# A change to a kernel

A Trainium2 kernel in Tile. Each change is traced through the code before it is run; then its result is given, and at the end why.

## The inputs

The reference program's inputs, by name, type and shape:

~~~text
x: float32 [4, 32, 128, 128]
L0_conv_norm1_w: float32 [1]
L0_conv_norm1_b: float32 [1]
L0_conv_Kcw: float32 [1, 32, 32, 17, 2]
L0_conv_Ksw: float32 [32, 1]
L0_conv_Qcw: float32 [1, 32, 32, 17, 2]
L0_conv_Qsw: float32 [32, 1]
L0_conv_Vcw: float32 [1, 32, 32, 17, 2]
L0_conv_Vsw: float32 [32, 1]
L0_conv_Pcw: float32 [32, 1, 64, 33, 2]
L0_conv_Psw: float32 [1, 32]
L0_conv_attn_w: float32 [1]
L0_conv_attn_b: float32 [1]
L0_conv_norm2_w: float32 [1]
L0_conv_norm2_b: float32 [1]
L0_conv_m0cw: float32 [1, 1, 64, 33, 2]
L0_conv_m0sw: float32 [1, 1]
L0_conv_m1cw: float32 [1, 1, 64, 33, 2]
L0_conv_m1sw: float32 [1, 1]
L0_conv_mon_w: float32 [1]
L0_conv_mon_b: float32 [1]
L1_attn_W1: float32 [256, 16]
L1_attn_b1: float32 [16]
L1_attn_w2: float32 [16, 1]
L1_attn_b2: float32 [1]
L1_ffn_router_w: float32 [128, 8]
L1_ffn_router_b: float32 [8]
L1_ffn_expert_w: float32 [8, 128, 128]
L1_ffn_expert_b: float32 [8, 128]
~~~

## The kernel

This version passes the check below. Parts that the changes do not touch are left out, as marked.

~~~python
import numpy as np
import concourse.bass as bass
import concourse.tile as tile
from concourse import mybir
from concourse.masks import make_identity
F32 = mybir.dt.float32
AF = mybir.ActivationFunctionType
ALU = mybir.AluOpType
AX = mybir.AxisListType
PSUM = bass.MemoryType.PSUM
P = 128
B, T, H, C = 4, 32, 128, 128
NH = 32
KX, KY = 64, 33
# ... lines 15 to 20 left out
NE = 8
IC = 1024
NB = IC // P
# ... lines 24 to 28 left out
def _constants():
# ... lines 30 to 34 left out
    rows = np.concatenate([c, -s, -c], 1)
# ... lines 36 to 48 left out
    twice_p = np.where(p[:, None] % 64 == 0, 1.0, 2.0)
    half = [(p[:, None] < 64).astype(np.float64), (p[:, None] >= 64).astype(np.float64)]
    rows_of = np.concatenate([twice_p * half[0], twice_p * half[1], *half], 1)
    same = (p[:, None] % 32 == np.arange(32)[None, :]).astype(np.float64)
    block = (p[:, None] // 32 == np.arange(4)[None, :]).astype(np.float64)
    eye = np.eye(32)
    comb = np.zeros((4, 32, 3, 32))
# ... lines 56 to 60 left out
    of_group = p[:, None] // 4 == np.arange(32)[None, :]
    by_p = np.concatenate(
        [rows, inv_rows, cols1, cols2, *mcol, same, block, twice_p, rows_of, comb.reshape(P, 96), halves, group, of_group / 4],
# ... lines 64 to 67 left out
KR = 64 + KY
NCONST = 192 + 128 + 2 * NX + 3 * KR + 32 + 4 + 1 + 4 + 96 + 64 + P + 32
NM = KX * KY
NK = 13
def _signs():
    groups = []
    a = 0
    for m in GROUP_SIZES:
        s = np.zeros((A + 1, 2**m), np.float32)
# ... lines 77 to 79 left out
        groups.append(s)
        a += m
    groups[0][A] = 1.0
    return np.concatenate(groups, 1)
def _inv_std(nc, small, out, var, eps, nhalf):
    n = out.shape[1]
# ... lines 86 to 98 stand in the diff
            eng = nc.sync if g % 16 == 0 else nc.scalar
            eng.dma_start(out=xt[:, g : g + GI], in_=x[b, g : g + GI].rearrange("t w c -> w t c"))
        return xt
    loaded = load(0)
    cst = const.tile([P, NCONST], F32, name="cst")
    nc.sync.dma_start(out=cst, in_=by_p)
    icols = const.tile([KR, 2, P], F32, name="icols")
    nc.sync.dma_start(out=icols, in_=inv_cols)
    icol, icol_m = icols[: 2 * KY, 0], icols[:, 1]
    at = [0]
    def columns(n):
        at[0] += n
        return cst[:, at[0] - n : at[0]]
    rows = columns(192)
    inv = columns(128)
    cols1, cols2 = columns(NX), columns(NX)
    mcol, mcol_re, mcol_im = columns(KR), columns(KR), columns(KR)
    same, block, twice, rows_of = columns(32), columns(4), columns(1), columns(4)
    comb, halves, group, of_group = columns(96), columns(64), columns(P), columns(32)
# ... lines 118 to 124 stand in the diff
    nc.vector.memset(one_of_8, 0.0)
    nc.vector.memset(one_of_8[:, 7:8], 1.0)
    ones = const.tile([P, P], F32, name="ones")
    nc.vector.memset(ones, 1.0)
    mre, mim, cross = [], [], []
    for n in range(2):
        w = const.tile([KR, 2, KX], F32, name=f"mw{n}")
        nc.vector.memset(w, 0.0)
        m = const.tile([KR, 2, KX], F32, name=f"mm{n}", tag="mm")
# ... lines 134 to 136 left out
        for r in (0, 64):
            for k in (slice(1, 32), slice(33, 64)):
# ... lines 139 to 143 left out
        wi = const.tile([KR, 2, KX], F32, name=f"mi{n}")
        nc.vector.tensor_scalar(wi[:, 0], w[:, 1], -1.0, None, ALU.mult)
        nc.vector.tensor_copy(wi[:, 1], w[:, 1])
        mre.append(w[:, 0])
        mim.append(wi)
    cross = const.tile([KR, KX], F32, name="cross")
    nc.vector.tensor_scalar(cross, mre[1], twice[:KR], None, ALU.mult)
    w_re = const.tile([P, KA, NH], F32, name="w_re")
    w_im = const.tile([P, KA, NH], F32, name="w_im")
    qk = const.tile([NH, NH], F32, name="qk")
    gb = const.tile([P, 2, 2, NM], F32, name="gb")
    hs = const.tile([NH, 4], F32, name="hs")
    nc.scalar.dma_start(out=hs, in_=heads)
    ks, qs, vs, psw = (hs[:, i : i + 1] for i in range(4))
    pv = const.tile([2 * NH, 1], F32, name="pv")
    nc.scalar.dma_start(out=pv[:NH], in_=heads[:, 2:3])
    nc.scalar.dma_start(out=pv[NH:], in_=heads[:, 2:3])
    psw2 = const.tile([2 * NH, 1], F32, name="psw2")
    nc.scalar.dma_start(out=psw2[:NH], in_=heads[:, 3:4])
    nc.scalar.dma_start(out=psw2[NH:], in_=heads[:, 3:4])
    nc.vector.tensor_mul(pv, pv, psw2)
    work = [
        tc.tile_pool(name="l0_grp", bufs=2),
# ... lines 167 to 181 stand in the diff
        out = per_image(name)
        if isinstance(b, float) or b.shape[1] == 1:
            nc.vector.tensor_scalar(out, a, b, None, op)
# ... lines 185 to 187 left out
    def inv_std(name, var, n=T):
        ve, r, t = (one(f"{name}{k}", n) for k in ("_ve", "", "_t"))
        nc.vector.tensor_scalar(ve, var, 1e-5, None, ALU.add)
        nc.scalar.activation(r, ve, AF.Ln)
        nc.scalar.activation(r, r, AF.Exp, scale=-0.5)
# ... lines 193 to 197 left out
    def stats(name, st):
        pk = small.tile([P, 2, T], F32, name="pk", tag="pk")
        sq = small.tile([P, T, 2], F32, name="pk_sq", tag="pk_sq")
        nc.vector.tensor_tensor(pk[:, 0], st[:, :, 1], st[:, :, 4], ALU.add)
        nc.vector.tensor_tensor(pk[:, 1], st[:, :, 2], st[:, :, 5], ALU.add)
        nc.vector.tensor_mul(sq, st[:, :, 1::3], st[:, :, 1::3])
# ... lines 204 to 207 left out
        m = ps.tile([P, 2, T], F32, name="m", tag="wide")
# ... lines 209 to 214 left out
    def forward(images, c1, c2, take, change=None):
        n = c1.shape[1]
        z = grp.tile([P, GI, 192], F32, name="z", tag="z")
# ... lines 218 to 224 left out
        for k in range(0, GI, 4):
            px = ps.tile([P, 4, n], F32, name="px", tag="b")
# ... lines 227 to 230 left out
    def forward_rows(images, take):
        z = grp.tile([P, GI, 2, KX], F32, name="zr", tag="z")
        for k in range(0, GI, 4):
            pz = ps.tile([P, 4, P], F32, name="pz4", tag="a")
            for j in range(4):
                nc.tensor.matmul(pz[:, j], images[k + j], rows[:, :P], start=True, stop=True)
            evacuate(z[:, k : k + 4].rearrange("p t r x -> p t (r x)"), pz)
            px = ps.tile([KR, 4, 2, KX], F32, name="px4", tag="b")
            four = slice(k, k + 4)
# ... lines 240 to 243 left out
    def inverse_rows(spec, take):
        for k in range(0, GI, 4):
            pv2 = ps.tile([P, 4, P], F32, name="pv4", tag="a")
            for j in range(4):
                nc.tensor.matmul(pv2[:, j], spec[:, k + j], icol_m, start=True, stop=True)
            v = grp.tile([P, 4, P], F32, name="vr", tag="v", bufs=3)
            evacuate(v, pv2)
            four = ps.tile([P, 4, C], F32, name="four4", tag="b")
            nc.tensor.matmul(four, inv, v, start=True, stop=True)
            take(k, four)
    def inverse(spec, take):
        for k in range(0, GI, 4):
            pv2 = ps.tile([2 * KY, 4, P], F32, name="pv2", tag="a")
            for j in range(4):
                nc.tensor.matmul(pv2[:, j], spec[:, k + j], inv, start=True, stop=True)
            v = grp.tile([2 * KY, 4, P], F32, name="v", tag="v", bufs=3)
            evacuate(v, pv2)
            four = ps.tile([P, 4, C], F32, name="four", tag="b")
# ... lines 262 to 270 stand in the diff
        nc.tensor.matmul(m, matrix, src, start=True, stop=True)
        return m
    def one(name, n=1):
        return small.tile([P, n], F32, name=name, tag=name)
    def image_sums(b, xt):
        rows8 = ps.tile([64, 4, C], F32, name="rows8", tag="wide")
        for g in GROUPS:
            xx2 = grp.tile([P, GI, C], F32, name="xx2", tag="pr", bufs=6)
            nc.scalar.activation(xx2, xt[:, g : g + GI], AF.Square)
            for h in range(2):
                m = g // 4 + h
                for k, src in enumerate((xt[:, 4 * m : 4 * m + 4], xx2[:, 4 * h : 4 * h + 4])):
# ... lines 283 to 289 left out
        ev = grp.tile([64, 4, C], F32, name="ev", tag="v", bufs=3)
        nc.scalar.copy(ev, rows8)
        s12 = ps.tile([P, 2, 512], F32, name="s12", tag="wide")[:, :, :T]
        for j in range(4):
            for k in range(2):
                r = slice(32 * k, 32 * k + 8)
                nc.tensor.matmul(s12[:, k, j::4], ev[r, j], ident[r, r], start=True, stop=True)
        sv = small.tile([P, 2, T], F32, name="sv", tag="pk_sq")
# ... lines 298 to 306 left out
        gr, _ = inv_std("gn_r", gv, 1)
        gs = one("gs")
        nc.vector.tensor_mul(gs, gm, gr)
        both = small.tile([P, 2, 32], F32, name="both", tag="both")
        nc.vector.tensor_scalar(both[:, 0], of_group, gr, None, ALU.mult)
        nc.vector.tensor_scalar(both[:, 1], of_group, gs, -1.0, ALU.mult, ALU.mult)
        by_group = small.tile([P, 2, 32], F32, name="by_group", tag="by_group")
        nc.vector.tensor_copy(by_group, sums("bg", ones, both))
        n = 1 + 2 * KY
        colg = small.tile([P, 2, n], F32, name="colg", tag="colg")
# ... lines 317 to 328 left out
        y12 = small.tile([P, 2, T], F32, name="y12", tag="pk")
# ... lines 330 to 339 left out
        nc.vector.tensor_tensor(yv, my[:, 1], yv, ALU.subtract)
        yr, _ = inv_std("n1_r", yv)
        ysc = scalars(ALU.mult, "n1_s", yr, par[:, N1W : N1W + 1])
# ... lines 343 to 349 stand in the diff
        out = []
        for ri in range(2):
            t = prep.tile([NH, KX, KA], F32, name=f"{name}_{ri}", tag=f"{tag}_{ri}")
            nc.gpsimd.memset(t, 0.0)
            nc.vector.tensor_copy(t[:, 0:16, :], raw[:, 0:16, :, ri])
            nc.vector.tensor_copy(t[:, 48:64, :], raw[:, 16:32, :, ri])
            c0 = prep.tile([NH, KX], F32, name=f"{name}_c0_{ri}", tag=f"c0_{ri}")
            nc.vector.tensor_copy(c0, t[:, :, 0])
            op = ALU.add if ri == 0 else ALU.subtract
            nc.vector.tensor_tensor(t[:, 1:, 0], c0[:, 1:], c0[:, :0:-1], op)
            nc.vector.tensor_scalar(t[:, 1:, 0], t[:, 1:, 0], 0.5, None, ALU.mult)
            if ri == 1:
                nc.vector.memset(t[:, 0:1, 0], 0.0)
            out.append(t)
# ... lines 364 to 368 left out
    t1 = prep.tile([NH, KX, KA], F32, name="t1")
    t2 = prep.tile([NH, KX, KA], F32, name="t2")
    wd = prep.tile([NH, KA, 2, KX], F32, name="wd", tag="wd")
    for part, (a, b, c, d, op) in enumerate(
# ... lines 373 to 376 left out
    ):
# ... lines 378 to 384 left out
        dst = (w_re, w_im)[part]
# ... lines 386 to 405 left out
    def spectra_of_images(b, xt, normed):
        _, colg, m128, ysc = normed
# ... lines 408 to 424 left out
        for part in range(2):
# ... lines 426 to 435 left out
    def value_weights():
# ... lines 437 to 442 left out
        for ri, (b, d, op) in enumerate(
            ((v_re, v_im, ALU.subtract), (v_im, v_re, ALU.add))
        ):
            g = prep.tile([NH, KX, KY], F32, name=f"g{ri}", tag="wd")
            nc.scalar.activation(g, pw[:, :, :, ri], AF.Copy, scale=vs)
# ... lines 448 to 451 left out
            nc.sync.dma_start(out=gd[ri], in_=g.rearrange("n x y -> n (x y)"))
            for k in range(2):
                nc.sync.dma_start(
                    out=gb[:, k, ri],
                    in_=gd[ri, 16 * k : 16 * k + 16].unsqueeze(0).to_broadcast([8, 16, NM]),
                )
    def attention_weights(b, front):
        xx, xm, _ = front
        xs = per_image("xs")
        nc.vector.tensor_copy(xs, xx[:, :, 0])
        xp = ps.tile([P, KA, T], F32, name="xp", tag="wide")
        for y0, n in ((0, 16), (16, 1)):
            nc.scalar.copy(xp[:, y0 : y0 + n], xm[:, y0 : y0 + n])
        tt = [P, T, T]
        so = ps.tile([T, T], F32, name="so", tag="wide")
        xh = per_image("xh")
        nc.vector.tensor_scalar(xh, xs, 0.5, None, ALU.mult)
        for yy in range(KA, 32):
            nc.tensor.matmul(so, xx[:, :, 1 + KY + yy], xx[:, :, 1 + KY + yy], start=yy == KA, stop=False)
        nc.tensor.matmul(so, xh, xs, start=False, stop=True)
        sod = grp.tile([T, T, T], F32, name="sod", tag="pr", bufs=6)
        nc.vector.tensor_tensor(
            sod,
            ident[:T, :T].unsqueeze(2).to_broadcast([T, T, T]),
            so.unsqueeze(1).to_broadcast([T, T, T]),
            ALU.mult,
        )
        sp = ps.tile([P, T, 16], F32, name="sp", tag="b")
        for yy in range(KA):
            xs_p = xp[:, yy].unsqueeze(2).to_broadcast(tt)
            xs_s = xm[:, yy].unsqueeze(2).to_broadcast(tt)
            pa = grp.tile(tt, F32, name="pa", tag="pr", bufs=6)
# ... lines 484 to 493 stand in the diff
                nc.tensor.matmul(
                    sp[32 * j : 32 * j + 32],
                    wt[:, yy],
                    pp[:, :, 16 * h : 16 * h + 16],
                    start=yy == 0,
                    stop=yy == KA - 1,
                )
        spt = grp.tile([P, T, 16], F32, name="spt", tag="v", bufs=3)
        nc.scalar.copy(spt, sp)
        nn = [2 * NH, T, 16]
        sc = ps.tile(nn, F32, name="sc", tag="wide")
# ... lines 505 to 519 left out
        ph = grp.tile(nn, F32, name="ph", tag="pr", bufs=6)
        mx = small.tile([2 * NH, 16], F32, name="mx", tag="mx")
        nc.vector.tensor_reduce(mx, sc.rearrange("n s t -> n t s"), AX.X, ALU.max)
        nc.vector.tensor_tensor(ph, sc, mx.unsqueeze(1).to_broadcast(nn), ALU.subtract)
        nc.scalar.activation(ph, ph, AF.Exp)
        sm = small.tile([2 * NH, 16], F32, name="sm", tag="mx")
        nc.vector.tensor_reduce(sm, ph.rearrange("n s t -> n t s"), AX.X, ALU.add)
        nc.vector.reciprocal(sm, sm)
        nc.vector.tensor_tensor(ph, ph, sm.unsqueeze(1).to_broadcast(nn), ALU.mult)
        prd = dram.tile([2, T, 16, T], F32, name=f"prd_{b}")
        pr = big.tile([P, 4, 2, T], F32, name=f"pr_{b}", tag="prob")
# ... lines 531 to 539 left out
            eng.dma_start(
                out=pr[:, :, k], in_=prd[k].rearrange("(i s) n t -> (s n) i t", i=4)
            )
# ... lines 543 to 554 stand in the diff
        if b + 1 < B:
            loaded = load(b + 1)
        ph, pr = weights
        cp = per_image("cp")
        sel = scalars(ALU.mult, "sel", same, ysc)
        for h in range(2):
            r = slice(32 * h, 32 * h + 32)
            cm = ps.tile([P, T, 16], F32, name="cm", tag="a")
            nc.tensor.matmul(cm, pv[r].to_broadcast([NH, P]), ph[r], start=True, stop=True)
            cd = grp.tile([P, T, 16], F32, name="cd", tag="v", bufs=3)
            nc.vector.tensor_tensor(cd, cm, sel.unsqueeze(2).to_broadcast([P, T, 16]), ALU.mult)
# ... lines 566 to 568 left out
        nc.vector.tensor_add(cp, cp, same)
        bd = small.tile([P, 4, T], F32, name="bd", tag="bd")
        nc.vector.tensor_tensor(
            bd,
            block.unsqueeze(2).to_broadcast([P, 4, T]),
            cp.unsqueeze(1).to_broadcast([P, 4, T]),
            ALU.mult,
        )
        q = big.tile([P, T, C], F32, name=f"q_{b}", tag="q")
        def skips(c0):
            px = ps.tile([P, 4, P], F32, name="pxt", tag="a")
            for k in range(4):
                for j in range(4):
                    nc.tensor.matmul(
                        px[32 * j : 32 * j + 32, k],
                        xt[:, :, c0 + 4 * k + j],
                        ident,
# ... lines 586 to 588 left out
            xq = grp.tile([P, 4, P], F32, name="xq", tag="v", bufs=3)
            for k in range(4):
                g = c0 // 4 + k
                nc.scalar.activation(
# ... lines 593 to 596 left out
                    scale=by_group[:, 0, g : g + 1],
                )
            sk = ps.tile([P, 16, T], F32, name="sk", tag="b")
# ... lines 600 to 603 left out
            nc.scalar.copy(q[:, :, c0 : c0 + 16], sk.rearrange("w c t -> w t c"))
        both = big.tile([P, 2, NM], F32, name=f"rs_{b}", tag="spec")
        rs = both[:, 0].rearrange("p (x y) -> p x y", y=KY)
        at_c = 0
        for x0 in range(0, KX, NK):
            nk = min(NK, KX - x0)
            m = nk * KY
            po = ps.tile([P, NK * KY], F32, name="po", tag="a")[:, :m]
            for i in range(4):
                xb = late.tile([P, 2, NK * KY], F32, name="xb", tag="xb")[:, :, :m]
                for r in range(2):
                    nc.sync.dma_start(
                        out=xb[:, r],
                        in_=xd[8 * i : 8 * i + 8, r, x0 : x0 + nk]
                        .rearrange("s x y -> s (x y)")
                        .unsqueeze(1)
                        .to_broadcast([8, 16, m]),
                    )
                xw = ps.tile([P, 2, 512], F32, name="xw", tag="wide")[:, :, :m]
                for r in range(2):
                    nc.scalar.copy(xw[:, r], xb[:, r])
                for k in range(2):
# ... lines 626 to 635 stand in the diff
                                po[32 * j : 32 * j + 32],
                                pr[:, i, k],
                                u[:, r],
# ... lines 639 to 644 left out
            nc.scalar.copy(rs[:, x0 : x0 + nk].rearrange("p x y -> p (x y)"), po)
        yf = both[:, 1].rearrange("p (t r y) -> p t r y", t=T, r=2)
        for y0 in range(0, KY, 8):
            n = min(8, KY - y0)
            py = ps.tile([P, 8, 2, T], F32, name="py", tag="b")
            for k in range(n):
                for part in range(2):
                    nc.tensor.matmul(
                        py[64 * part : 64 * part + 64, k],
                        rs[:, :, y0 + k],
                        comb[:, 32 * part : 32 * part + 64],
# ... lines 656 to 659 left out
        st = grp.tile([P, T, 6], F32, name="st", tag="st")
        for g in GROUPS:
            def add_p(k, four):
                i = slice(g + k, g + k + 4)
                nc.vector.tensor_tensor(q[:, i], q[:, i], four, ALU.add)
                for t in range(g + k, g + k + 4):
                    nc.vector.bn_stats(st[:, t], q[:, t])
            inverse(yf[:, g : g + GI].rearrange("p t r y -> p t (r y)"), add_p)
        qm, qv = stats("q", st)
        qr, _ = inv_std("q_r", qv)
# ... lines 670 to 672 left out
        r2, _ = inv_std("r2", va)
# ... lines 674 to 681 left out
        def spectra(layer, src):
            spec = big.tile([KR, T, 2, KX], F32, name="spec", tag="spec")
            sq = big.tile([KR, 2, T // 2, 2, KX], F32, name="sqs", tag="yq"[layer])
            shape = [KR, 4, 2, KX]
# ... lines 686 to 691 left out
            for g in GROUPS:
                def weighted(k, px):
                    i = slice(g + k, g + k + 4)
                    part = grp.tile(shape, F32, name="part", tag="part", bufs=2)
# ... lines 696 to 703 left out
        def weighed(name, sq, weights=None):
            s = small.tile([KR, T // 2], F32, name=f"{name}_s", tag=f"{name}_s")
            for k in range(0, T // 2, 8):
                part = sq[:, k : k + 8]
# ... lines 708 to 721 left out
            m = ps.tile([P, T], F32, name="ms", tag="wide")
            for h in range(2):
                k = h + (0 if weights is None else 2)
                by_row = rows_of[:KR, k : k + 1].to_broadcast([KR, P])
# ... lines 726 to 742 left out
        gl = big.tile([P, T, C], F32, name=f"g_{b}", tag="y")
        st = grp.tile([P, T, 6], F32, name="st", tag="st")
        for g in GROUPS:
            def gelu(k, four):
                for j in range(4):
# ... lines 748 to 751 left out
                    nc.scalar.activation(
                        gl[:, t],
                        gl[:, t],
                        AF.Gelu,
                        bias=hb[:, t : t + 1],
                        scale=hs0[:, t : t + 1],
                    )
# ... lines 759 to 771 stand in the diff
        s1 = par[:, S1 : S1 + 1]
        nc.vector.tensor_mul(vc, vc, r1)
        nc.vector.tensor_scalar(vc, vc, s1, 2.0, ALU.mult, ALU.mult)
        nc.vector.tensor_mul(v1, v1, r1)
# ... lines 776 to 779 left out
        rm, _ = inv_std("rm", v1)
# ... lines 781 to 783 left out
        cq = scalars(ALU.mult, "cq", ra, qm)
        cg = scalars(ALU.mult, "cg", c2, glm)
        nc.vector.tensor_tensor(cq, cq, cg, ALU.add)
# ... lines 787 to 793 stand in the diff
                nc.scalar.activation(
                    gl[:, t],
                    gl[:, t],
                    AF.Identity,
                    bias=cq[:, t : t + 1],
                    scale=c2[:, t : t + 1],
                )
            nc.gpsimd.tensor_tensor(xr[:, i], xr[:, i], gl[:, i], ALU.add)
            def last(k, four):
                for j in range(4):
                    t = g + k + j
                    nc.vector.scalar_tensor_tensor(
                        xr[:, t], four[:, j], c3[:, t : t + 1], xr[:, t], ALU.mult, ALU.add
# ... lines 807 to 812 stand in the diff
    nc = tc.nc
    nblk = T
    pools = [
# ... lines 816 to 819 left out
        tc.tile_pool(name="l1_ps", bufs=1, space=PSUM),
    ]
    const, keys, work, small, ps = (p.__enter__() for p in pools)
    tc.keep_in_program_order(nc.scalar.preload_act_table_set("natural_log_exp_and_others"))
    ident = const.tile([P, P], F32, name="ident1")
    make_identity(nc, ident)
    par = const.tile([P, NSMALL], F32, name="par1")
    nc.sync.dma_start(out=par, in_=small_row.partition_broadcast(P))
    nhalf = const.tile([P, 1], F32, name="nhalf1")
    nc.vector.memset(nhalf, -0.5)
    wr = const.tile([P, NE], F32, name="wr")
    nc.sync.dma_start(out=wr, in_=router_w)
    we = const.tile([P, NE, C], F32, name="we")
    nc.scalar.dma_start(out=we, in_=expert_w.rearrange("e d c -> d e c"))
    later = const.tile([P, 2, P], F32, name="later")
    nc.gpsimd.memset(later, 1.0)
    nc.gpsimd.affine_select(
# ... lines 837 to 841 left out
        pattern=[[0, 2], [1, P]],
        channel_multiplier=-1,
    )
    rank = const.tile([P, NE], F32, name="rank")
    for e in range(NE):
        nc.vector.memset(rank[:, e : e + 1], float(NE - e))
    centre = const.tile([P, P + 1], F32, name="centre")
    nc.vector.tensor_scalar(centre[:, :P], ident, 1.0 / C, None, ALU.subtract)
    nc.vector.memset(centre[:, P:], 1.0 / C)
    def misc(name):
        return ps.tile([P, 512], F32, name=name, tag="m")
# ... lines 853 to 897 left out
    def norm_pieces(src, dst, nb, beside=True):
        st = small.tile([P, NB, 6], F32, name="st", tag="ln_st", bufs=3)
        mv = small.tile([P, NB, 2], F32, name="mv", tag="ln_mv", bufs=3)
        r = small.tile([P, NB], F32, name="r", tag="ln_r", bufs=3)
        mr = small.tile([P, NB], F32, name="mr", tag="ln_mr", bufs=3)
        engine = nc.gpsimd if beside else nc.vector
# ... lines 904 to 909 left out
        def scale():
# ... lines 911 to 921 left out
        after = [(NONE, 0.6, 0.0, lambda k=k: aggregate(k)) for k in range(0, nb, 4)]
# ... lines 923 to 956 left out
        sums, after = norm_pieces(xc, own_kx, NB, beside)
# ... lines 958 to 962 left out
    def finish(b, i0, nb, att):
# ... lines 964 to 966 left out
        def stat(tag):
            return small.tile([P, NB], F32, name=tag, tag=tag)[:, :nb]
# ... lines 969 to 986 left out
        hot1, hot2, wgt = (
            small.tile([P, NB, NE], F32, name=n, tag=n)[:, :nb] for n in ("hot1", "hot2", "wgt")
        )
        top1, top2, vm, w1 = (stat(n) for n in ("top1", "top2", "vm", "w1"))
        at = {}
# ... lines 992 to 998 left out
        def first():
# ... lines 1000 to 1035 left out
        sums, after = norm_pieces(xc, x2, nb)
# ... lines 1037 to 1061 left out
    live = {}
    def begin(c, beside=True):
        b, i0 = chunks[c]
        if i0 == 0:
            own = (keys.tile([P, nblk, C], F32, name=f"kx_{b}", tag="kx"),) + tuple(
                keys.tile([P, nblk * P], F32, name=f"{n}_{b}", tag=n) for n in ("ke", "kf")
            )
        else:
            own = state[c - 1][0]
        qs, norm, pieces = prepare(b, i0, own, beside)
        state[c] = (own, qs)
        return norm, pieces
    def operands(u, part):
        c, h, _, _, parts = units[u]
# ... lines 1076 to 1082 left out
    def products(u):
        todo = []
# ... lines 1085 to 1097 left out
        for o, _, _, k, q in sorted(todo, key=lambda t: (t[1] > 0, t[2])):
            nc.tensor.matmul(o, k, q, start=True, stop=True)
    def attend(u):
        c, h, _, is_last, parts = units[u]
# ... lines 1102 to 1125 left out
    norm_1, todo = begin(1, beside=False)
# ... lines 1127 to 1129 left out
    end, ended, ending, keeper = first_unit[1] - 1, [], [], []
    with tc.manual_schedule():
        for u in range(len(units) + 4):
            products(u)
            if u < len(units):
                lo = units[u][2]
# ... lines 1136 to 1139 left out
            if 0 <= u - 1 < len(units):
                v = u - 1
                lo = units[v][2]
# ... lines 1143 to 1149 left out
            if u < len(units):
                lo = units[u][2]
                r = live[u, "r"]
                nc.scalar.activation(r[:, :, lo:], r[:, :, lo:], AF.Exp, scale=-1.0)
            if 0 <= u - 2 < len(units):
                c, h, lo, _, parts = units[u - 2]
                e = live[u - 2, "e"]
                nc.scalar.activation(e[:, lo:], e[:, lo:], AF.Exp)
                if parts[0][0] >= chunks[c][1] + h * QB:
                    own = e[:, lo : lo + len(parts) * P].rearrange("p (k c) -> p k c", c=P)
                    nc.gpsimd.tensor_tensor(own, own, later[:, : len(parts)], ALU.mult)
            if 0 <= u - 4 < len(units):
                attend(u - 4)
                c, h, _, is_last, _ = units[u - 4]
# ... lines 1164 to 1168 left out
            if starts and u >= starts[0][0] and not todo:
                _, c, end = starts.pop(0)
                todo = sum(begin(c), [])
# ... lines 1172 to 1174 left out
            queues = sorted(ended, key=lambda p: len(p) <= 2 * NB)
            queues.insert(0 if hurry else 2, todo)
            pe, dve, pool = False, 0.0, 0.0
            for pieces in queues:
                while pieces:
                    kind, t_dve, t_pool, piece = pieces[0]
# ... lines 1181 to 1265 left out
~~~

## The check

Each version is built for the chip and then run in the instruction-level simulator with its race detector on. The run must end, and the outputs must be finite and agree with the reference within bounds. A version can fail by a data race, a semaphore race, a deadlock, NaN or inf, wrong values, a read of memory that it has not written, or a refusal by the build. The simulator fills memory that was never written with NaN and refuses most reads of bytes that still belong to an earlier tile. Tile gives a tile its slot at its first write; tiles of one tag take their slots in the order in which the code first writes them, while other ready work may be reordered; a deadlock over slots is found when the kernel is built.

## Change 1, to the kernel above

~~~diff
--- before.py
+++ after.py
@@ -86,13 +86,379 @@
     ve = small.tile([P, n], F32, name="ve", tag=f"ve{n}")
     nc.vector.tensor_scalar(ve, var, eps, None, ALU.add)
     nc.gpsimd.tensor_tensor(out, ve, nhalf.to_broadcast([P, n]), ALU.pow)
+def _rearranged(ids, pattern, sizes):
+    def groups(side):
+        out, inside = [], False
+        for tok in side.replace("(", " ( ").replace(")", " ) ").split():
+            if tok in "()":
+                inside = tok == "("
+                if inside:
+                    out.append([])
+            elif inside:
+                out[-1].append(tok)
+            else:
+                out.append([tok])
+        return out
+    left, right = (groups(side) for side in pattern.split("->"))
+    size = dict(sizes)
+    for names, n in zip(left, ids.shape):
+        known = int(np.prod([size[a] for a in names if a in size]))
+        for a in names:
+            if a not in size:
+                size[a] = n // known
+    flat = [a for names in left for a in names]
+    ids = ids.reshape([size[a] for a in flat])
+    ids = ids.transpose([flat.index(a) for names in right for a in names])
+    return ids.reshape([int(np.prod([size[a] for a in names])) for names in right])
+class _View:
+    def __init__(self, tile, part, ids, steps=()):
+        self.tile, self.part, self.ids, self.steps = tile, part, ids, steps
+    @property
+    def shape(self):
+        return [self.part[1] - self.part[0], *self.ids.shape]
+    def _view(self, ids, step, part=None):
+        return _View(self.tile, part or self.part, ids, self.steps + (step,))
+    def __getitem__(self, at):
+        if self.ids is None:
+            return self._view(None, ("__getitem__", (at,), {}))
+        rows, *rest = at if isinstance(at, tuple) else (at,)
+        lo, hi, _ = rows.indices(self.part[1] - self.part[0])
+        part = (self.part[0] + lo, self.part[0] + hi)
+        return self._view(self.ids[tuple(rest)], ("__getitem__", (at,), {}), part)
+    def rearrange(self, pattern, **sizes):
+        ids = self.ids
+        if ids is not None:
+            ids = _rearranged(ids[None], pattern, sizes)[0]
+        return self._view(ids, ("rearrange", (pattern,), sizes))
+    def unsqueeze(self, axis):
+        ids = self.ids if self.ids is None else np.expand_dims(self.ids, axis - 1)
+        return self._view(ids, ("unsqueeze", (axis,), {}))
+    def to_broadcast(self, shape):
+        ids = self.ids if self.ids is None else np.broadcast_to(self.ids, shape[1:])
+        return self._view(ids, ("to_broadcast", (shape,), {}))
+    def get(self):
+        v = self.tile.get()
+        for name, args, kw in self.steps:
+            v = getattr(v, name)(*args, **kw)
+        return v
+    def places(self):
+        if self.ids is None:
+            return np.zeros(1, int)
+        ids = self.ids[tuple(slice(None) if s else slice(0, 1) for s in self.ids.strides)]
+        return np.unique(ids // 512) if self.tile.space == "psum" else ids.ravel()
+    def rows(self):
+        return (0, P) if self.ids is None or self.tile.space == "psum" else self.part
+class _Tile:
+    def __init__(self, ring, space, n, make):
+        self.ring, self.space, self.make, self.real = ring, space, make, None
+        self.uses, self.readers, self.writer = [], [], np.full((4, n), -1)
+    def get(self):
+        if self.real is None:
+            self.real = self.make()
+        return self.real
+class _Ring:
+    def __init__(self, n):
+        self.n, self.free, self.held, self.queues = n, [0.0] * n, {}, {}
+    def allows(self, tile, first):
+        stage = tile.stage
+        if not self.free or self.queues[stage][0] is not tile:
+            return False
+        if stage == first or stage == min(s for s, q in self.queues.items() if q):
+            return True
+        others = sum(n for s, n in self.held.items() if s != first)
+        return others < (self.n if self.n < 3 else self.n // 2 + 1) - (self.n < 3)
+class _Pool:
+    def __init__(self, pool, space, bufs):
+        self.pool, self.space, self.bufs, self.rings = pool, space, bufs, {}
+    def tile(self, shape, dtype, name, tag=None, bufs=None):
+        ring = self.rings.setdefault(tag or name, _Ring(bufs or self.bufs))
+        kw = {k: v for k, v in (("tag", tag), ("bufs", bufs)) if v is not None}
+        def make():
+            return self.pool.tile(shape, dtype, name=name, **kw)
+        if self.space == "dram":
+            return _View(_Tile(ring, "dram", 1, make), (0, P), None)
+        ids = np.arange(int(np.prod(shape[1:]))).reshape(shape[1:])
+        n = -(-ids.size // 512) if self.space == "psum" else ids.size
+        return _View(_Tile(ring, self.space, n, make), (0, shape[0]), ids)
+class _Op:
+    def __init__(self, n, ways):
+        self.n, self.ways, self.deps, self.users = n, ways, {}, []
+        self.stage = 0
+        self.start = self.end = None
+class _Engine:
+    def __init__(self, work, name):
+        self.work, self.name = work, name
+    def __getattr__(self, op):
+        return lambda *args, **kw: self.work.either((self.name, op, args, kw))
+TABLES = {AF.Ln: "log", AF.Exp: "log", AF.Gelu: "gelu"}
+class Work:
+    ENGINES = ("tensor", "vector", "scalar", "gpsimd", "sync")
+    def __init__(self, tc):
+        self.tc, self.nc, self.ops, self.stage = tc, tc.nc, [], 0
+        for name in self.ENGINES:
+            setattr(self, name, _Engine(self, name))
+    def pool(self, pool, space="sbuf", bufs=1):
+        return _Pool(pool, space, bufs)
+    def either(self, *ways):
+        op = _Op(len(self.ops), ways)
+        op.stage = self.stage
+        self.ops.append(op)
+        out, ins = set(), {}
+        for _, name, args, kw in ways:
+            to = kw["out"] if "out" in kw else args[0]
+            for v in (*args, *kw.values()):
+                if isinstance(v, _View):
+                    ins[id(v)] = v
+            out.add(id(to))
+        kinds = {w[0] for w in ways}
+        for key, v in ins.items():
+            t, q = v.tile, slice(v.rows()[0] // 32, -(-v.rows()[1] // 32))
+            ids = v.places()
+            if not t.uses or t.uses[-1] is not op:
+                t.uses.append(op)
+            if t.uses[0] is not op:
+                op.deps.setdefault(t.uses[0], None)
+            before = np.unique(t.writer[q][:, ids])
+            for w in before[before >= 0]:
+                same = {k[0] for k in self.ops[w].ways} == kinds == {"tensor"}
+                self._after(op, self.ops[w], key not in out or not same)
+            if key in out:
+                hit = np.zeros(t.writer.shape, bool)
+                hit[q, ids] = True
+                left = []
+                for reader, rq, rids in t.readers:
+                    if reader is not op and hit[rq][:, rids].any():
+                        self._after(op, reader, False)
+                    if not hit[rq][:, rids].all():
+                        left.append((reader, rq, rids))
+                t.readers = left
+                t.writer[q, ids] = op.n
+            else:
+                t.readers.append((op, q, ids))
+        return op
+    @staticmethod
+    def _after(op, other, data):
+        if other is not op:
+            op.deps[other] = bool(op.deps.get(other)) or data
+    def give(self, op, way=0):
+        engine, name, args, kw = op.ways[way]
+        got = lambda v: v.get() if isinstance(v, _View) else v
+        f = getattr(getattr(self.nc, engine), name)
+        return f(*(got(v) for v in args), **{k: got(v) for k, v in kw.items()})
+    def flush(self):
+        tiles = {}
+        for op in self.ops:
+            ins = self.give(op, op.n % len(op.ways))
+            if op.ways[0][1] == "preload_act_table_set":
+                self.tc.keep_in_program_order(ins)
+            for t in self._tiles(op):
+                tiles[id(t)] = t
+        for t in tiles.values():
+            t.uses, t.readers = [], []
+            t.writer[:] = -1
+        self.ops = []
+    @staticmethod
+    def _tiles(op):
+        tiles = {}
+        for _, _, args, kw in op.ways:
+            for v in (*args, *kw.values()):
+                if isinstance(v, _View):
+                    tiles[id(v.tile)] = v.tile
+        return tiles.values()
+    @staticmethod
+    def _size(v):
+        return int(np.prod(v.shape[1:]))
+    def cost(self, way):
+        engine, name, args, kw = way
+        if name == "dma_start":
+            return 450.0 if engine == "sync" else 150.0, False
+        sb = lambda v: not isinstance(v, _View) or v.tile.space == "sbuf"
+        tensors = [v for v in (*args, *kw.values()) if hasattr(v, "shape")]
+        n = self._size(tensors[0])
+        ins = [v for v in tensors[1:] if self._size(v) > 1 or self._size(tensors[0]) == 1]
+        if engine == "scalar":
+            return (370.0 if "scale" in kw and hasattr(kw["scale"], "shape") else 200.0) + 0.834 * n, False
+        if engine == "gpsimd":
+            if name == "memset":
+                return 100.0 + 0.9 * n, False
+            return 170.0 + 2.15 * n, True
+        n = max(self._size(v) for v in tensors)
+        two = name in ("tensor_tensor", "tensor_mul", "tensor_add", "scalar_tensor_tensor")
+        if name == "memset":
+            return 60.0 + 0.5 * n, False
+        if name == "bn_stats":
+            return 280.0, False
+        if two:
+            full = [v for v in tensors[1:] if self._size(v) == self._size(tensors[0])]
+            locked = len(full) > 1 and all(sb(v) for v in full)
+        else:
+            locked = name in ("tensor_copy", "tensor_scalar") and all(sb(v) for v in tensors)
+            if locked:
+                return 120.0 + 0.55 * n, True
+        return 145.0 + (70.0 if name.startswith("scalar") else 0.0) + 1.04 * n, locked
+    def plan(self, rank):
+        ops = self.ops
+        for op in ops:
+            op.left = len(op.deps)
+            for d in op.deps:
+                d.users.append(op)
+            op.costs = [(0.0, False) if w[0] == "tensor" else self.cost(w) for w in op.ways]
+        rings, tiles = {}, {}
+        for op in ops:
+            op.new = None
+            for t in self._tiles(op):
+                if id(t) not in tiles:
+                    tiles[id(t)] = t
+                    t.todo = len(t.uses)
+                    rings[id(t.ring)] = t.ring
+                    t.stage = op.stage
+                    if t.real is not None:
+                        t.ring.free.pop()
+                        t.ring.held[t.stage] = t.ring.held.get(t.stage, 0) + 1
+                    else:
+                        op.new = t
+                        t.ring.queues.setdefault(t.stage, []).append(t)
+        todo = {}
+        for op in ops:
+            todo[op.stage] = todo.get(op.stage, 0) + 1
+        rank(ops)
+        ready = {e: [] for e in self.ENGINES}
+        free = dict.fromkeys(self.ENGINES, 0.0)
+        port = {"vector": 0.0, "gpsimd": 0.0}
+        pe = {"mode": None, "tiles": {}, "drain": 0.0}
+        table = ["log"]
+        order = []
+        def enter(op, at):
+            op.ready = at
+            for k, w in enumerate(op.ways):
+                ready[w[0]].append((op, k))
+        def ready_at(op):
+            at = 0.0
+            for d, data in op.deps.items():
+                if data is None or not data and [d.engine] == [w[0] for w in op.ways]:
+                    at = max(at, d.start)
+                else:
+                    at = max(at, d.end + 60.0)
+            return at
+        def begin(op, k):
+            e, name, args, kw = op.ways[k]
+            at = max(op.ready, free[e])
+            if op.new is not None:
+                if not op.new.ring.allows(op.new, min(todo)):
+                    return None
+                at = max(at, min(op.new.ring.free))
+            if e in port and (op.costs[k][1] or e == "gpsimd"):
+                at = max(at, port["gpsimd" if e == "vector" else "vector"])
+            return at
+        def run(op, k, at):
+            e, name, args, kw = op.ways[k]
+            op.engine, op.way = e, k
+            if op.new is not None:
+                ring = op.new.ring
+                ring.free.remove(min(ring.free))
+                ring.queues[op.stage].pop(0)
+                ring.held[op.stage] = ring.held.get(op.stage, 0) + 1
+            if e == "tensor":
+                out, st, mv = args[:3]
+                n, m = self._size(mv), self._size(st)
+                if name == "transpose":
+                    n, m = m, n
+                rows = st.part if isinstance(st, _View) else (0, st.shape[0])
+                cls = lambda x: 32 if x <= 32 else 64 if x <= 64 else P
+                mode = (cls(rows[1] - rows[0]), cls(m))
+                where = (rows[0] // 32, out.part[0] // 32)
+                if pe["mode"] != mode:
+                    at = max(at, pe["drain"]) + 100.0
+                    pe["mode"], pe["tiles"] = mode, {}
+                if mode == (P, P):
+                    at = max(at, pe["tiles"].get(0, 0.0))
+                    took = 2 * max(0.835 * n, 110.0 if m > 64 else 64.0)
+                    pe["tiles"][0] = at + took
+                    free[e] = at + took
+                else:
+                    at = max(at, pe["tiles"].get(where, 0.0))
+                    took = 2 * (max(0.835 * n, 60.0) + (105.0 if n > 200 else 63.0))
+                    pe["tiles"][where] = at + took
+                    free[e] = at + 14.0
+                pe["drain"] = max(pe["drain"], at + took)
+                op.start, op.end = at, at + took + 110.0
+            else:
+                took, locked = op.costs[k]
+                if e == "scalar" and len(args) > 2 and TABLES.get(args[2], table[0]) != table[0]:
+                    table[0] = TABLES[args[2]]
+                    at += 1283.0
+                op.start, op.end = at, at + took
+                free[e] = op.end
+                if e in port and (locked or e == "gpsimd"):
+                    port[e] = op.end
+                if name == "dma_start":
+                    v = next(v for v in (kw["out"], kw["in_"]) if isinstance(v, _View) and v.ids is not None)
+                    op.end = max(op.end, dma[0]) + 4.0 * self._size(v) * (v.part[1] - v.part[0]) / 190
+                    dma[0] = op.end
+                    op.end += 2000.0
+            order.append((op.start, len(order), op))
+            for e2 in {w[0] for w in op.ways}:
+                ready[e2] = [r for r in ready[e2] if r[0] is not op]
+            for t in self._tiles(op):
+                t.todo -= 1
+                if t.todo == 0:
+                    t.ring.held[t.stage] -= 1
+                    t.ring.free.append(max(u.end for u in t.uses) + 60.0)
+            todo[op.stage] -= 1
+            if not todo[op.stage]:
+                del todo[op.stage]
+            for u in op.users:
+                u.left -= 1
+                if u.left == 0:
+                    enter(u, ready_at(u))
+        dma = [0.0]
+        for op in ops:
+            if not op.left:
+                enter(op, 0.0)
+        for _ in ops:
+            best = None
+            for e in self.ENGINES:
+                soon = [(b, r) for r in ready[e] if (b := begin(*r)) is not None]
+                if not soon:
+                    continue
+                first = min(b for b, _ in soon)
+                b, r = min(
+                    (x for x in soon if x[0] <= first + 20.0), key=lambda x: (x[1][0].rank, x[0])
+                )
+                if best is None or b < best[0]:
+                    best = (b, r)
+            assert best is not None, "no operation can begin"
+            run(*best[1], best[0])
+        self.length = max(op.end for op in ops)
+        now = "log"
+        with self.tc.manual_schedule():
+            for _, _, op in sorted(order, key=lambda x: x[:2]):
+                args = op.ways[op.way][2]
+                if op.engine == "scalar" and len(args) > 2:
+                    want = TABLES.get(args[2], now)
+                    if want != now and want == "log":
+                        self.nc.scalar.preload_act_table_set("natural_log_exp_and_others")
+                    now = want
+                self.give(op, op.way)
+        self.ops = []
+def _to_end(ops):
+    for op in reversed(ops):
+        own = {"tensor": 300.0, "sync": 4000.0}.get(op.ways[0][0], op.costs[0][0])
+        op.path = own + 60.0 + max((u.path for u in op.users), default=0.0)
+        op.rank = -op.path
+def _as_given(ops):
+    for op in ops:
+        op.rank = op.n
 def layer0(
     tc, x, kcw, qcw, vcw, pcw, modes_w, modes_m, heads, small_row, by_p, inv_cols, dram, x1
 ):
-    nc = tc.nc
+    nc = Work(tc)
     pools = [tc.tile_pool(name="l0_const", bufs=1), tc.tile_pool(name="l0_ps", bufs=2, space=PSUM)]
     pools.append(tc.tile_pool(name="l0_x", bufs=2))
-    const, ps, images = (p.__enter__() for p in pools)
+    const, ps, images = (
+        nc.pool(p.__enter__(), *kind) for p, kind in zip(pools, ((), ("psum", 2), ("sbuf", 2)))
+    )
+    dram = nc.pool(dram, "dram")
     def load(b):
         xt = images.tile([P, T, C], F32, name=f"x_{b}", tag="x")
         for g in range(0, T, GI):
@@ -118,7 +484,7 @@
     par = const.tile([P, NSMALL], F32, name="par")
     nc.sync.dma_start(out=par, in_=small_row.partition_broadcast(P))
     ident = const.tile([P, P], F32, name="ident")
-    make_identity(nc, ident)
+    make_identity(tc.nc, ident.get())
     mean_w = const.tile([P, P], F32, name="mean_w")
     nc.vector.memset(mean_w, 0.5 / P)
     one_of_8 = const.tile([P, 39], F32, name="one_of_8")
@@ -167,15 +533,10 @@
         tc.tile_pool(name="l0_small", bufs=1),
         tc.tile_pool(name="l0_modes", bufs=1),
     ]
-    grp, small, modes = (p.__enter__() for p in work)
+    grp, small, modes = (nc.pool(p.__enter__(), "sbuf", n) for p, n in zip(work, (2, 1, 1)))
     pools += work
-    flip = [0]
     def evacuate(out, in_):
-        flip[0] = (flip[0] + 1) % 3
-        if flip[0]:
-            nc.scalar.copy(out, in_)
-        else:
-            nc.vector.tensor_copy(out, in_)
+        nc.either(("scalar", "copy", (out, in_), {}), ("vector", "tensor_copy", (out, in_), {}))
     def per_image(name):
         return small.tile([P, T], F32, name=name, tag=name)
     def scalars(op, name, a, b):
@@ -262,9 +623,7 @@
             for j in range(4):
                 nc.tensor.matmul(four[:, j], v[:, j], icol, start=True, stop=True)
             take(k, four)
-    def logarithms():
-        tc.keep_in_program_order(nc.scalar.preload_act_table_set("natural_log_exp_and_others"))
-    logarithms()
+    nc.scalar.preload_act_table_set("natural_log_exp_and_others")
     GROUPS = range(0, T, GI)
     def sums(name, matrix, src):
         m = ps.tile(list(src.shape), F32, name=name, tag="wide")
@@ -343,7 +702,7 @@
         return by_group, colg, m128, ysc
     normed = image_sums(0, loaded)
     prep_pool = tc.tile_pool(name="l0_prep", bufs=1)
-    prep = prep_pool.__enter__()
+    prep = nc.pool(prep_pool.__enter__())
     def padded(src, name, tag):
         raw = prep.tile([NH, 32, KA, 2], F32, name=f"{name}_raw", tag="raw", bufs=2)
         nc.sync.dma_start(out=raw, in_=src)
@@ -484,10 +843,10 @@
             pb = grp.tile(tt, F32, name="pb", tag="pr", bufs=6)
             for k, t in enumerate((pa, pb)):
                 other = xm[:, k * KA + yy].unsqueeze(1).to_broadcast(tt)
-                if k == 0 or yy % 3 == 2:
-                    nc.vector.tensor_tensor(t, xs_p, other, ALU.mult)
-                else:
-                    nc.gpsimd.tensor_tensor(t, xs_s, other, ALU.mult)
+                nc.either(
+                    ("vector", "tensor_tensor", (t, xs_p, other, ALU.mult), {}),
+                    ("gpsimd", "tensor_tensor", (t, xs_s, other, ALU.mult), {}),
+                )
             for j, (wt, pp, h) in enumerate(
                 (w, p, h) for w, p in ((w_re, pa), (w_im, pb)) for h in range(2)
             ):
@@ -543,12 +902,14 @@
         return ph, pr
     front = spectra_of_images(0, loaded, normed)
     value_weights()
+    nc.flush()
     prep_pool.__exit__(None, None, None)
     work = [tc.tile_pool(name="l0_big", bufs=1), tc.tile_pool(name="l0_xb", bufs=3)]
-    big, late = (p.__enter__() for p in work)
+    big, late = (nc.pool(p.__enter__(), "sbuf", n) for p, n in zip(work, (1, 3)))
     pools += work
     weights = attention_weights(0, front)
     for b in range(B):
+        nc.stage = 2 * b + 1
         xt = loaded
         by_group, _, _, ysc = normed
         xd = front[2]
@@ -626,10 +987,10 @@
                     for ri in range(2):
                         u = grp.tile([P, 2, NK * KY], F32, name="u", tag="pr", bufs=6)[:, :, :m]
                         gk = gb[:, k, ri, x0 * KY : x0 * KY + m].unsqueeze(1).to_broadcast([P, 2, m])
-                        if (2 * k + ri + 4 * i) % 8 in (1, 4, 6):
-                            nc.gpsimd.tensor_tensor(u, xb, gk, ALU.mult)
-                        else:
-                            nc.vector.tensor_tensor(u, xw, gk, ALU.mult)
+                        nc.either(
+                            ("vector", "tensor_tensor", (u, xw, gk, ALU.mult), {}),
+                            ("gpsimd", "tensor_tensor", (u, xb, gk, ALU.mult), {}),
+                        )
                         for r in range(2):
                             j = 2 * ri + r
                             nc.tensor.matmul(
@@ -759,13 +1120,16 @@
                     nc.vector.bn_stats(st[:, t], gl[:, t])
             inverse_rows(spec[:, g : g + GI].rearrange("p t r x -> p t (r x)"), gelu)
             add_attention(g)
-        logarithms()
         if b + 1 < B:
+            nc.stage = 2 * b + 2
             normed = image_sums(b + 1, loaded)
+            nc.stage = 2 * b + 1
         glm, glv = stats("gl", st)
         spec, sq = spectra(1, gl)
         if b + 1 < B:
+            nc.stage = 2 * b + 2
             front = spectra_of_images(b + 1, loaded, normed)
+            nc.stage = 2 * b + 1
         v1 = weighed("v1", sq[:, 0])
         vc = weighed("vc", sq[:, 1], cross)
         r1, _ = inv_std("r1", v1)
@@ -787,7 +1151,9 @@
         nc.vector.tensor_scalar(cq, cq, -1.0, par[:, AB : AB + 1], ALU.mult, ALU.add)
         nc.vector.tensor_scalar(cq, cq, par[:, MB : MB + 1], None, ALU.add)
         if b + 1 < B:
+            nc.stage = 2 * b + 2
             weights = attention_weights(b + 1, front)
+            nc.stage = 2 * b + 1
         for g in GROUPS:
             i = slice(g, g + GI)
             for t in range(g, g + GI):
@@ -807,6 +1173,7 @@
                     )
             inverse_rows(spec[:, i].rearrange("p t r x -> p t (r x)"), last)
             nc.sync.dma_start(out=x1[b, i].rearrange("t w c -> w t c"), in_=xr[:, i])
+    nc.plan(_as_given)
     for p in reversed(pools):
         p.__exit__(None, None, None)
 def layer1(tc, x1, w1t_in, signs, vec17, expert_w, expert_b, router_w, small_row, out):
~~~

### Trace

1. The diff, hunk by hunk.
- Hunk 1: adds `_View`, `_Tile`, `_Ring`, `_Pool`, `_Op`, `Work`. `nc = Work(tc)` records instructions; pools `const`, `ps` (2 bufs), `images` (2 bufs), `dram` are wrapped; a real tile is made at its first `get()`.
- Hunk 2: `make_identity(tc.nc, ident.get())` is emitted at once.
- Hunk 3: wraps `grp`, `small`, `modes`; `evacuate` becomes `nc.either` of scalar and vector.
- Hunk 4: the table preload is recorded; `logarithms` goes.
- Hunk 5: wraps `prep`.
- Hunk 6: `pa`/`pb` (tag `pr`, 6 bufs): vector on PSUM `xs_p`, or gpsimd on SBUF `xs_s`.
- Hunk 7: `nc.flush()` before the prep pool exits; wraps `big`, `late`; `nc.stage = 2*b+1`.
- Hunk 8: `u` (tag `pr`): vector on PSUM `xw`, or gpsimd on SBUF `xb`.
- Hunks 9, 10: `logarithms()` removed; next-batch work gets stage `2*b+2`.
- Hunk 11: `nc.plan(_as_given)` orders everything recorded after the flush and emits it under `manual_schedule`.

2. Do the wrappers accept the printed calls? Every printed `tile(...)` passes `name=`. `__getitem__` needs a slice first: `w[:, 0]`, `icols[: 2 * KY, 0]`, `pv[r]`, `ev[r, j]`, `ident[r, r]`, `xt[:, :, c0 + 4 * k + j]` all have one. DRAM views such as `gd[ri]` and `prd[k]` return early on `self.ids is None`. `_rearranged` on `"w c t -> w t c"` and `"n s t -> n t s"` keeps the first name first, so `[0]` drops the dummy axis. `sums` uses `src.shape`, which `_View` supplies: `both` gives [128, 2, 32]. The left-out lines are not checked.

3. Engine legality of `either`. The gpsimd ways name `xs_s` (from `xm`), `other`, `xb` and `gk`, the operands of the removed gpsimd branches; the PSUM tiles `xp` and `xw` occur only in the vector ways, each with one PSUM input. The Trainium skill, "PSUM — Partial Sum Buffer", bars GpSimd from PSUM and allows VectorE one PSUM tensor input. Both rules hold. `evacuate` offers only scalar and vector. `xp` and `xw` are written by `nc.scalar.copy` on either choice, so no read loses its writer.

4. The flush. `self.give(op, op.n % len(op.ways))` emits in recorded order, outside `manual_schedule`, so first writes per tag keep the old order. `ident` is written before any recorded reader is emitted. The preload has `args[0]` a string, so `to` is harmless, and `flush` wraps it in `keep_in_program_order`. Prep tiles are created inside `flush`, which precedes `prep_pool.__exit__`.

5. Can the planned order swap a write and a read? `either` adds RAW and WAW edges from `t.writer` and WAR edges from `t.readers`. Emission sorts by `(op.start, len(order))`. `ready_at` gives at least `d.start` for every dependency, `begin` gives at least `op.ready`, and `run` only raises `at`. On equal starts the dependency has the lower run index. So each recorded dependency is emitted in order, and Tile places semaphores from that order. In-place cases: `activation(ph, ph, AF.Exp)` has one object, key in `out`, and gets both the writer edge and the reader edges. `tensor_tensor(q[:, i], q[:, i], four, ...)` has two view objects; the input one adds the RAW edge and is dropped as a reader of itself by `reader is not op`. DRAM tiles use the single place 0, which orders more than needed. Only `args[0]` or `out=` counts as written; a second output would be untracked, and no printed call has one.

6. PSUM accumulation. `places()` maps to `ids // 512` and `rows()` to all partitions, so every write into one bank is chained. `po`: 429 columns, place 0; the matmuls for i = 0..3 form a WAW chain and keep their order, so `start` comes first. `so`: chain from `yy == KA` to the `xh, xs` matmul. `sp` and `rows8` likewise. `xw` [2, 512] sliced to `:m`: places 0 and 1, aligned to banks. `px` [P, 4, n] is sized by `n = c1.shape[1]`, the 1 + 2 * KY = 67 columns of `colg`; different `j` write different columns, and each column's writes share places and stay chained.

7. Row tiles in one bank. `s12[:, k, j::4]` uses bank k for row tile k. `cm` is one tile per `h`, and each new tile of tag `a` takes whichever of the 2 slots is free, with reuse gated by the release of the earlier tile, which needs its reader `cd` done.

8. Tiles alive over the flush. In `plan`, each tile with `t.real is not None` pops one ring slot. `x_0` holds one of 2 `x` slots, so `x_1` takes the other; `x_2` waits for `x_0`'s last use. `by_group`, `ysc`, `xx`, `xm`, `ident`, `cst` each pop from a ring of their own tag. A pop from an empty list needs more live pre-flush tiles than bufs. Their stage is that of the first use: `by_group` gets stage 1, `xm` stage 0, and `held` rises and falls under the same `t.stage`.

9. Can the planner stall on `no operation can begin`? `allows` lets the lowest unfinished stage take any free slot. For n = 2 the limit is `others < 1`; for n = 6, `others < 4`; for n = 3, `others < 2`; for n = 1, `others < 0`, so a later stage enters only when it is the lowest stage still queued. Trip b = 0: stage 0 is attention of batch 0, stage 1 the main part, stage 2 the front of batch 1. Could stage 2 take single-slot `by_group` early? The slot is held by batch 0's tile until `skips` ends, then freed; stage 2 is the lowest queued. `pr_1` (stage 2, tag `prob`) waits for `pr_0`'s readers in stage 1, which do not need stage 2. Tag `pk`: `y12` (stage 2) waits until all stage-1 `pk` tiles are allocated. Tag `spec`: `rs_1` (stage 3) follows the stage-1 tiles. Risk: stage 2 holding one `wide` slot while stage 1 needs two at once; `rows8` needs a second `wide` slot (`s12`) only after `ev` frees it. `so` is freed by `sod`; `xp` is held through the `yy` loop, which needs `pr` slots, of which stage 1 returns its own. Last trip b = 3 has only stage 7. Some `wide` users are left out.

10. Does Tile's slot use match the plan? A new tile starts at or after `min(ring.free)`, which is the last user's end plus 60, so in emitted order every user of the old tile precedes the new first write. `op.deps.setdefault(t.uses[0], None)` keeps that write first. Live tiles per tag never exceed bufs in emitted order, so no slot cycle forms.

11. Tables. `plan` inserts a log/exp preload when a Gelu run ends. The Trainium skill, "ScalarE: Activation LUTs", warns that a missing function gives wrong results silently, and states that the back end puts a load before each activation needing one; the preload only saves loads. `tensors[0]` in `cost` never meets a preload, since the only recorded one is flushed.

12. Pool sizes and tags are unchanged. The emitted order respects every tracked dependency and slot count. The riskiest new access is a next-batch write into a single-slot tag such as `by_group` or `prob`; it is closed by `t.ring.free.append(max(u.end for u in t.uses) + 60.0)`. The remaining exposure is a planner stall or an untracked second output in left-out lines. The forecast is a pass.

Verdict before the run: it passes the check (chance of passing: 66 in 100).

### Result

The version passed the check.

## Why change 1 passed

A near version deadlocked:

~~~text
DeadlockException: Deadlock detected!
Tile x_2_618 (needed by I-619, InstDMACopy from kernel.py::246) is waiting for a slot of tag 'x' of pool 'l0_x' (bufs=2); all of that tag's slots are held by x_0_84, x_1_598.
Tile xb_643 (needed by I-644, InstDMACopy from kernel.py::246) is waiting for a slot of tag 'xb' (without tag= or offset=, a tile's tag is its name) of pool 'l0_xb' (bufs=3); all of that tag's slots are held by xb_614, xb_627, xb_634.
If the tiles on a line above must be live at the same time, raise bufs= for their tag or give some of them another tag.
  line 1623, in kernel: with tile.TileContext(nc) as tc, tc.tile_pool(
~~~

From that version to this one (the hunks that bear on the fault; 3 others are left out):

~~~diff
--- before.py
+++ after.py
@@ -218,4 +217,6 @@
             if not t.uses or t.uses[-1] is not op:
                 t.uses.append(op)
+            if t.uses[0] is not op:
+                op.deps.setdefault(t.uses[0], None)
             before = np.unique(t.writer[q][:, ids])
             for w in before[before >= 0]:
@@ -335,7 +336,5 @@
             at = 0.0
             for d, data in op.deps.items():
-                if not data and d.engine == "tensor" == op.ways[0][0]:
-                    at = max(at, d.start)
-                elif not data and d.engine == op.ways[0][0] and len(op.ways) == 1:
+                if data is None or not data and [d.engine] == [w[0] for w in op.ways]:
                     at = max(at, d.start)
                 else:
~~~

The weak point is slot timing under `manual_schedule`. The check's rule is that Tile gives a tile its slot at its first write. `plan` gates only `op.new`, the first recorded user, through `allows` and `min(op.new.ring.free)`.

`load` writes `xt[:, g : g + GI]` in several DMAs, and `xb[:, r]` is written in two. These cover disjoint places, so `t.writer` links none of them. The line `op.deps.setdefault(t.uses[0], None)` ties every later user to the gated one, and `data is None` in `ready_at` holds it to `d.start`. The sort on `(op.start, len(order))` then emits the gated write first.

The near version lacks that edge. A later DMA of `load` reads only `x`, has no dependency, and enters at 0.0. It is emitted early and asks for a slot before the plan has granted that tile one. The message fits: `x_2_618` waits on tag 'x' (bufs=2) held by `x_0_84` and `x_1_598`, and `xb_643` waits on three held `xb` slots. The message does not name the cycle. Likely the waiting DMAs block their queues ahead of work that the holders' readers need.

The original kernel has the same `load` and `xb` lines. There they were traced in program order outside `manual_schedule`.

On a chip. No chip run of this version is shown, and a pass in the simulator leaves that open.

The trace in hindsight. The forecast was right. Step 10 decided it by quoting `op.deps.setdefault(t.uses[0], None)`.

Step 5 is false at "the input one adds the RAW edge and is dropped as a reader". The output view is walked first: it adds the edge and sets `t.writer`. The input view then finds only `op` and is appended to `t.readers`.

Step 12 is false at "closed by `t.ring.free.append(...)`". The hunks shown leave that line as it is. It gates only `op.new`, which is enough for `by_group`, written whole by one copy, but not for a single-slot tile such as `both`, whose `both[:, 0]` and `both[:, 1]` are disjoint writes; step 10's line closes that.

Steps 2, 6 and 9 rested on left-out lines. The pass settles the planner stall; it shows no effect of an untracked second output in the simulator.

To carry over. When a change reorders emission with its own slot model, check tiles filled by several disjoint writes (DMAs per slice). Where the model gates only one write, as here the first recorded one, hold every other such write behind it, since Tile gives a tile its slot at its first write, whichever of them that is.
